# A change to a kernel

A Trainium2 kernel in Tile for eight cores. Each change is traced through the code before it is run; then its result is given, and at the end why.

## The inputs

From the reference program:

~~~python
kernel_name = 'mk_metaformer_d1_conv_nchw384_0df0a3'
~~~

The reference program's inputs, by name, type and shape, before any split over the cores:

~~~text
x: bfloat16 [8, 384, 32, 32]
L0_conv_qkv_w: bfloat16 [384, 1152]
L0_conv_qkv_b: bfloat16 [1152]
L0_conv_proj_w: bfloat16 [384, 384]
L0_conv_proj_b: bfloat16 [384]
L0_conv_mlp_w1: bfloat16 [2, 192]
L0_conv_mlp_b1: bfloat16 [192]
L0_conv_mlp_w2: bfloat16 [192, 8]
L0_conv_mlp_b2: bfloat16 [8]
L0_ffn_W1: bfloat16 [1536, 384]
L0_ffn_b1: bfloat16 [1536]
L0_ffn_W2: bfloat16 [384, 1536]
L0_ffn_b2: bfloat16 [384]
~~~

## The kernel

This version passes the check below. Lines that stand in the diff are not repeated here, as marked.

~~~python
from contextlib import ExitStack
import ml_dtypes
import numpy as np
import concourse.bass as bass
from concourse import mybir
from concourse.libnrt import PhysicalAddress, get_dma_mask_from_physical, logical_to_physical_core_id
F = mybir.dt.float32
B = mybir.dt.bfloat16
ACT = mybir.ActivationFunctionType
ALU = mybir.AluOpType
AX = mybir.AxisListType
ET = mybir.EngineType
LIM = 127.99999
SC = 48.0 ** -0.5
def input_shard_spec():
    return {"x": (("core_a", "core_b", "hbm"), None, None, None)}
def fl(ap):
# ... lines 18 to 24 stand in the diff
    x = ins["x"]
    qkv_w, qkv_b = ins["L0_conv_qkv_w"], ins["L0_conv_qkv_b"]
    proj_w, proj_b = ins["L0_conv_proj_w"], ins["L0_conv_proj_b"]
    mw1, mb1, mw2 = ins["L0_conv_mlp_w1"], ins["L0_conv_mlp_b1"], ins["L0_conv_mlp_w2"]
    W1, b1, W2, b2 = ins["L0_ffn_W1"], ins["L0_ffn_b1"], ins["L0_ffn_W2"], ins["L0_ffn_b2"]
    egrid = nc.dram_tensor("egrid", [8, 4032], B)
# ... lines 31 to 170 stand in the diff
                in_=proj_w[:, :].rearrange("(j e d) n -> e d j n", e=2, d=48)[hh])
        gm = c.tile([128, 2], F, name="gm")
# ... lines 173 to 232 stand in the diff
        ous = {}
        def norm_a(j, n, pv):
            ou = w.tile([128, 512], B, name="ou", tag="ou")
            nc.vector.tensor_copy(ou[:], pv[:])
            ous[j, n] = ou
        def norm_b(j, n):
            ou = ous[j, n]
            lp = psM.tile([128, 512], F, name="lp", tag="mi")
            for q in range(4):
                nc.tensor.matmul(lp[:, 2 * q:2 * q + 2], lhsT=ou[:, q * 128:(q + 1) * 128], rhs=sel[:],
# ... lines 243 to 264 stand in the diff
            nc.vector.tensor_reduce(nm2[:, 0:5], ps[:, 0:380].rearrange("p (g f) -> p g f", g=5), AX.X, ALU.add)
        def bin_scale(nm, cnt):
            nc.vector.tensor_scalar(nm[:], nm[:], 1.0 / cnt, None, op0=ALU.mult)
        def bin_apply(wt, g, gs, nm):
# ... lines 269 to 276 stand in the diff
            ps = psM.tile([128, 512], F, name="psp", tag="mi")
            sl = slice(n * 512, (n + 1) * 512)
            for j in range(4):
                nc.tensor.matmul(ps[:], lhsT=wp[:, j, m * 128:(m + 1) * 128], rhs=oT[j][:, sl],
                                 start=(j == 0), stop=(j == 3))
# ... lines 282 to 374 stand in the diff
            mx1 = c.tile([128, 1], F, name="mx1" + tag)
            nc.vector.tensor_reduce(mx1[:], mx[:], AX.X, ALU.max)
            tp = psM.tile([128, 512], F, name="tpg", tag="mi")
            nc.tensor.transpose(tp[0:1, 0:128], mx1[:], idf[:])
            g = c.tile([1, 4], F, name="g" + tag)
            nc.vector.tensor_reduce(g[:, 0:1], tp[0:1, 0:128], AX.X, ALU.max)
            nc.vector.tensor_scalar(g[:, 1:2], g[:, 0:1], 1e-5, 1.0 / 128.0, op0=ALU.add, op1=ALU.mult)
            nc.vector.reciprocal(g[:, 2:3], g[:, 1:2])
            gb = psM.tile([128, 512], F, name="gb", tag="mi")
            nc.tensor.matmul(gb[:, 0:1], lhsT=onesf[0:1, :], rhs=g[:, 2:3], start=True, stop=True)
            s = c.tile([128, 1], F, name="s" + tag)
            if mult is None:
                nc.vector.tensor_copy(s[:], gb[:, 0:1])
            else:
                nc.vector.tensor_tensor(s[:], gb[:, 0:1], mult[:], op=ALU.mult)
            return s
        y = lt.tile([128, 12, 1024], B, name="y")
        mx = c.tile([128, 24], F, name="mx")
# ... lines 393 to 399 stand in the diff
                                     start=(k == 0), stop=(k == 2))
# ... lines 401 to 410 stand in the diff
            for o in range(3):
                for n in range(2):
                    nc.tensor.matmul(accs(o, n), lhsT=w2t[:, m, o * 128:(o + 1) * 128], rhs=y[:, m, n * 512:(n + 1) * 512],
                                     start=(m == 0), stop=(m == 11))
        z = lt.tile([128, 3, 1024], F, name="z")
        mz = c.tile([128, 6], F, name="mz")
        for o in range(3):
            for n in range(2):
                sl = slice(n * 512, (n + 1) * 512)
                nc.scalar.activation(z[:, o, sl], accs(o, n), ACT.Identity, bias=b2f[:, o:o + 1])
                nc.vector.tensor_reduce(mz[:, 2 * o + n:2 * o + n + 1], z[:, o, sl], AX.X, ALU.max, apply_absolute_value=True)
        s2 = gscale(mz, msk, "2")
        ob = [c.tile([128, 1024], B, name=f"ob{o}") for o in range(3)]
        for o in range(3):
            nc.vector.tensor_scalar(z[:, o], z[:, o], s2[:, 0:1], LIM, op0=ALU.mult, op1=ALU.min)
            nc.vector.scalar_tensor_tensor(ob[o][:], in0=z[:, o], scalar=-LIM, in1=t[:, o], op0=ALU.max, op1=ALU.add)
        ev = [lt.tile([128, 8, 1024], B, name=f"ev{o}") for o in range(3)]
        with tc.collective(replica_groups=[list(range(8))], shared_outs=[e[:] for e in ev], sems=3) as cc:
            for arm in tc.SwitchCoreId([ET.Pool], n=512):
                r = arm.logical % 8
                dst = logical_to_physical_core_id(arm.logical - r, arm.node_id_4, trn_type="TRN2")
                pa = PhysicalAddress.from_phys(dst)
                mask = get_dma_mask_from_physical(arm.pa.phys, dst)
                total = 0
                for q in range(8):
                    pq = logical_to_physical_core_id(arm.logical - r + q, arm.node_id_4, trn_type="TRN2")
                    total += bin(get_dma_mask_from_physical(pq, dst)).count("1")
                for o in range(3):
                    cc.remote_dma(ev[o][:, r], ob[o][:], remote_sem=cc.sems[o], pid=pa.pnc, routing_id=pa.rid,
                                  dma_engine_mask=mask)
                if r == 0:
                    for o in range(3):
                        cc.wait_inc(cc.sems[o], total, acquire=[ev[o][:]])
        for k in tc.Switch({ET.SP: pid}, 8):
            if k == 0:
                for o in range(3):
                    for r in range(0, 8, 4):
                        nc.sync.dma_start(out=outs[0][r:r + 4, o * 128:(o + 1) * 128].rearrange("r p h w -> p r (h w)"),
                                          in_=ev[o][:, r:r + 4])
~~~

## The check

Each version is built for the chip and then run in the instruction-level simulator with its race detector on. The run must end, and the outputs must be finite and agree with the reference within bounds. A version can fail by a data race, a semaphore race, a deadlock, NaN or inf, wrong values, a read of memory that it has not written, or a refusal by the build. The simulator fills memory that was never written with NaN and refuses most reads of bytes that still belong to an earlier tile. Tile gives a tile its slot at its first write; tiles of one tag take their slots in the order in which the code first writes them, while other ready work may be reordered; a deadlock over slots is found when the kernel is built. The race detector takes semaphore waits and drains, with what follows from them, as order. Queue order serves between TensorE's matmuls and transposes, except in the row-tile case below; on another engine it does not order a compute instruction's write after an earlier compute instruction's read, whatever the distance. It also counts as data races, when nothing orders them, two engines on one PSUM bank and 32-partition quadrant, reads included; two matmuls from different row tiles of one tiling mode into one bank and quadrant; and two Pool instructions in which different Q7 cores both read or both write the same 16 partitions, the cores being counted from each operand's start partition. A wait on an engine's compute instruction covers its earlier compute instructions. Most reads of SBUF or PSUM bytes last written under another tensor's name are refused, padding included.

## Change 1, to the kernel above

~~~diff
--- before.py
+++ after.py
@@ -18,7 +18,7 @@
     return ap.rearrange("p a b -> p (a b)")
 def _consts():
     u, cc = np.meshgrid(31.0 - np.arange(63), 31.0 - np.arange(64), indexing="ij")
-    rel = np.stack([u.reshape(-1), cc.reshape(-1)]).astype(ml_dtypes.bfloat16)
+    rel = np.stack([u.reshape(-1), cc.reshape(-1), np.full(4032, 31.0)]).astype(ml_dtypes.bfloat16)
     return rel
 def kernel(tc, ins, outs):
     nc = tc.nc
@@ -31,140 +31,213 @@
     pidm = nc.inline_tensor(np.array([[1.0]] * 5 + [[0.0]] * 3, dtype=np.float32), "ffnmask")
     reld = nc.inline_tensor(_consts(), "reltab")
     idd = nc.inline_tensor(np.eye(128, dtype=np.float32), "ident")
+    idbd = nc.inline_tensor(np.eye(128).astype(ml_dtypes.bfloat16), "identb")
     pid = nc.sync.partition_id()
     with tc.sbuf_pool(name="c", bufs=1) as c, tc.sbuf_pool(name="w", bufs=2) as w, \
-            tc.psum_pool(name="s", bufs=2) as psS, tc.psum_pool(name="pv", bufs=2) as psV, \
-            tc.psum_pool(name="mi", bufs=2) as psM, ExitStack() as st:
+            tc.psum_pool(name="s", bufs=3) as psS, tc.psum_pool(name="pv", bufs=1) as psV, \
+            tc.psum_pool(name="mi", bufs=1) as psM, ExitStack() as st:
         early = st.enter_context(ExitStack())
         ep = early.enter_context(tc.sbuf_pool(name="early", bufs=1))
-        rel = ep.tile([2, 4032], B, name="rel")
-        nc.sync.dma_start(out=rel[:], in_=reld[:, :])
-        w1s = c.tile([2, 192], B, name="w1s")
-        nc.scalar.dma_start(out=w1s[:], in_=mw1[:, :])
-        mbb = c.tile([128, 2], B, name="mbb")
-        nc.scalar.dma_start(out=mbb[:, 0:1], in_=mb1[0:128].unsqueeze(1))
-        for e in range(2):
-            nc.scalar.dma_start(out=mbb[64 * e:64 * e + 64, 1:2], in_=mb1[128:192].unsqueeze(1))
+        ms = st.enter_context(tc.manual_schedule(
+            engines={ET.PE, ET.Activation, ET.DVE, ET.Pool, ET.SP}))
+        rel = ep.tile([3, 4032], B, name="rel")
+        nc.scalar.dma_start(out=rel[:], in_=reld[:, :])
+        w1s = c.tile([3, 192], B, name="w1s")
+        nc.scalar.dma_start(out=w1s[0:2], in_=mw1[:, :])
+        nc.scalar.dma_start(out=w1s[2:3], in_=mb1[:].unsqueeze(0))
+        nc.scalar.preload_act_table_set("gelu_and_others")
         xt = c.tile([128, 3, 1024], B, name="xt")
         xv = x[0].rearrange("(k p) h w -> p k (h w)", p=128)
         for n in range(2):
             nc.sync.dma_start(out=xt[:, :, n * 512:(n + 1) * 512], in_=xv[:, :, n * 512:(n + 1) * 512])
-        idf = c.tile([128, 128], F, name="idf")
-        nc.scalar.dma_start(out=idf[:], in_=idd[:, :])
-        wraw = c.tile([128, 3, 1152], B, name="wraw")
-        wqv = qkv_w[:, :].rearrange("(k p) n -> p k n", p=128)
-        nc.sync.dma_start(out=wraw[:], in_=wqv)
+        idb = c.tile([128, 128], B, name="idb")
+        nc.sync.dma_start(out=idb[:], in_=idbd[:, :])
         w2b = c.tile([128, 3, 8], B, name="w2b")
         nc.vector.memset(w2b[:], 0.0)
-        nc.scalar.dma_start(out=w2b[:, 0], in_=mw2[0:128, :])
-        nc.scalar.dma_start(out=w2b[0:64, 1], in_=mw2[128:192, :])
-        nc.scalar.dma_start(out=w2b[64:128, 2], in_=mw2[128:192, :])
-        bqb = c.tile([128, 4], B, name="bqb")
+        wraw = c.tile([128, 3, 1152], B, name="wraw")
+        nc.sync.dma_start(out=wraw[:], in_=qkv_w[:, :].rearrange("(k p) n -> p k n", p=128))
+        nc.sync.dma_start(out=w2b[:, 0], in_=mw2[0:128, :])
+        nc.sync.dma_start(out=w2b[0:64, 1], in_=mw2[128:192, :])
+        nc.sync.dma_start(out=w2b[64:128, 2], in_=mw2[128:192, :])
+        bqb = c.tile([128, 8], B, name="bqb")
         nc.vector.memset(bqb[:], 0.0)
         for hh in range(2):
-            nc.scalar.dma_start(
-                out=bqb[hh * 64:hh * 64 + 48, :],
+            nc.sync.dma_start(
+                out=bqb[hh * 64:hh * 64 + 48, 0:4],
                 in_=qkv_b[0:384].rearrange("(j e d) -> e d j", e=2, d=48)[hh])
-        bv = c.tile([1, 384], B, name="bv")
-        nc.scalar.dma_start(out=bv[:], in_=qkv_b[768:1152].unsqueeze(0))
-        small = c.tile([128, 18], B, name="small")
-        nc.scalar.dma_start(out=small[:, 0:3], in_=proj_b[:].rearrange("(k p) -> p k", p=128))
-        nc.scalar.dma_start(out=small[:, 3:6], in_=b2[:].rearrange("(k p) -> p k", p=128))
-        nc.scalar.dma_start(out=small[:, 6:18], in_=b1[:].rearrange("(k p) -> p k", p=128))
-        msk = c.tile([128, 1], F, name="msk")
-        nc.sync.dma_start(out=msk[:], in_=pidm[bass.ds(pid, 1), :].broadcast_to([128, 1]))
+        idf = c.tile([128, 128], F, name="idf")
+        nc.sync.dma_start(out=idf[:], in_=idd[:, :])
         w1t = c.tile([128, 3, 1536], B, name="w1t")
         nc.sync.dma_start_transpose(out=w1t[:], in_=W1[:, :])
         w2t = c.tile([128, 12, 384], B, name="w2t")
         nc.sync.dma_start_transpose(out=w2t[:], in_=W2[:, :])
+        for hh in range(2):
+            nc.sync.dma_start(
+                out=bqb[hh * 64:hh * 64 + 48, 4:8],
+                in_=qkv_b[768:1152].rearrange("(j e d) -> e d j", e=2, d=48)[hh])
+        small = c.tile([128, 18], B, name="small")
+        nc.sync.dma_start(out=small[:, 0:3], in_=proj_b[:].rearrange("(k p) -> p k", p=128))
+        nc.sync.dma_start(out=small[:, 3:6], in_=b2[:].rearrange("(k p) -> p k", p=128))
+        nc.sync.dma_start(out=small[:, 6:18], in_=b1[:].rearrange("(k p) -> p k", p=128))
+        msk = c.tile([128, 1], F, name="msk")
+        nc.sync.dma_start(out=msk[:], in_=pidm[bass.ds(pid, 1), :].broadcast_to([128, 1]))
         ones = c.tile([128, 128], B, name="ones")
         nc.vector.memset(ones[:], 1.0)
         onesf = c.tile([1, 128], F, name="onesf")
         nc.vector.memset(onesf[:], 1.0)
-        mbf = c.tile([128, 2], F, name="mbf")
-        nc.vector.tensor_copy(mbf[:], mbb[:])
+        mhalf = c.tile([128, 4], F, name="mhalf")
+        nc.vector.memset(mhalf[:], -0.5)
+        w2f = c.tile([128, 3, 32], F, name="w2f")
+        nc.vector.memset(w2f[:], 0.0)
+        qT = [c.tile([128, 1024], B, name=f"qT{j}") for j in range(4)]
+        kT = [c.tile([128, 1024], B, name=f"kT{j}") for j in range(4)]
+        vs = [c.tile([128, 8, 2, 64], B, name=f"vs{j}") for j in range(4)]
+        wqk = [c.tile([128, 3, 2, 2, 64], B, name=f"wqk{j}") for j in range(4)]
+        for j in range(4):
+            nc.vector.memset(wqk[j][:, :, :, :, 48:64], 0.0)
+            nc.vector.memset(vs[j][:, :, :, 48:64], 1.0)
+        wp = c.tile([128, 4, 384], B, name="wp")
+        nc.gpsimd.memset(wp[:], 0.0)
+        xn = c.tile([128, 3, 1024], B, name="xn", tag="xn")
         hidA = ep.tile([128, 4, 1008], F, name="hidA")
         hidB = ep.tile([128, 2, 1008], F, name="hidB")
-        for n in range(4):
+        def relmm(i):
             ps = psS.tile([128, 2, 512], F, name="ps", tag="s")
             for m in range(2):
-                nc.tensor.matmul(ps[:, m, 0:504], lhsT=w1s[:, 0:128],
-                                 rhs=rel[:, n * 1008 + m * 504:n * 1008 + m * 504 + 504], start=True, stop=True)
-            nc.scalar.activation(hidA[:, n].rearrange("p (m f) -> p m f", m=2),
-                                 ps[:, :, 0:504], ACT.Gelu, bias=mbf[:, 0:1], scale=1.0 / 31.0)
-        for n in range(2):
-            ps = psS.tile([128, 2, 512], F, name="ps", tag="s")
+                if i < 4:
+                    nc.tensor.matmul(ps[:, m, 0:504], lhsT=w1s[:, 0:128],
+                                     rhs=rel[:, i * 1008 + m * 504:i * 1008 + m * 504 + 504], start=True, stop=True)
+                else:
+                    for e in range(2):
+                        o = (2 * e + i - 4) * 1008 + m * 504
+                        nc.tensor.matmul(ps[64 * e:64 * e + 64, m, 0:504], lhsT=w1s[:, 128:192],
+                                         rhs=rel[:, o:o + 504], start=True, stop=True, skip_group_check=True)
+            dst = hidA[:, i] if i < 4 else hidB[:, i - 4]
+            nc.scalar.activation(dst.rearrange("p (m f) -> p m f", m=2), ps[:, :, 0:504], ACT.Gelu, scale=1.0 / 31.0)
+        gp = []
+        def gridmm(kc):
+            if not gp:
+                gp.append(psV.tile([128, 512], F, name="gp0", tag="pv"))
+                gp.append(psM.tile([128, 512], F, name="gp1", tag="mi"))
             for m in range(2):
-                for e in range(2):
-                    o = (2 * e + n) * 1008 + m * 504
-                    nc.tensor.matmul(ps[64 * e:64 * e + 64, m, 0:504], lhsT=w1s[:, 128:192],
-                                     rhs=rel[:, o:o + 504], start=True, stop=True, skip_group_check=True)
-            nc.scalar.activation(hidB[:, n].rearrange("p (m f) -> p m f", m=2),
-                                 ps[:, :, 0:504], ACT.Gelu, bias=mbf[:, 1:2], scale=1.0 / 31.0)
-        w2f = c.tile([128, 3, 32], F, name="w2f")
-        nc.vector.memset(w2f[:], 0.0)
-        nc.vector.tensor_copy(w2f[:, :, 0:8], w2b[:])
-        gp = [psV.tile([128, 512], F, name=f"gp{m}", tag="pv") for m in range(2)]
-        for m in range(2):
-            for kc in range(2):
                 for q in range(4):
                     hid = hidA[:, q] if kc == 0 else hidB[:, q % 2]
                     nc.tensor.matmul(gp[m][32 * q:32 * q + 32, 0:504], lhsT=w2f[:, 0 if kc == 0 else 1 + q // 2],
                                      rhs=hid[:, m * 504:m * 504 + 504],
                                      start=(kc == 0), stop=(kc == 1), skip_group_check=True)
-        nc.scalar.preload_act_table_set("natural_log_exp_and_others")
-        def ln_stats(src, n, eps, sq, tag):
-            sl = slice(n * 512, (n + 1) * 512)
-            mps = psM.tile([128, 512], F, name="mps", tag="mi")
-            vps = psM.tile([128, 512], F, name="vps", tag="mi")
-            for k in range(3):
-                nc.tensor.matmul(mps[:], lhsT=ones[:], rhs=src[:, k, sl], start=(k == 0), stop=(k == 2))
-            for k in range(3):
-                nc.tensor.matmul(vps[:], lhsT=ones[:], rhs=sq[:, k], start=(k == 0), stop=(k == 2))
-            mean = w.tile([128, 512], F, name="mean", tag="mean")
-            nc.vector.tensor_scalar(mean[:], mps[:], 1.0 / 384.0, None, op0=ALU.mult)
-            m2 = w.tile([128, 512], F, name="m2", tag="m2")
-            nc.vector.tensor_tensor(m2[:], mean[:], mean[:], op=ALU.mult)
-            var = w.tile([128, 512], F, name="var", tag="var")
-            nc.vector.scalar_tensor_tensor(var[:], in0=vps[:], scalar=1.0 / 384.0, in1=m2[:],
-                                           op0=ALU.mult, op1=ALU.subtract)
-            nc.vector.tensor_scalar(var[:], var[:], 0.0, eps, op0=ALU.max, op1=ALU.add)
-            nc.scalar.activation(var[:], var[:], ACT.Ln)
-            rs = w.tile([128, 512], B, name="rs", tag="rs")
-            nc.scalar.activation(rs[:], var[:], ACT.Exp, scale=-0.5)
-            return mean, rs
-        def ln_apply(src, dst, n, mean, rs):
-            sl = slice(n * 512, (n + 1) * 512)
-            d = w.tile([128, 3, 512], B, name="d", tag="d")
-            nc.vector.tensor_tensor(d[:], src[:, :, sl], mean[:].unsqueeze(1).broadcast_to([128, 3, 512]), op=ALU.subtract)
-            nc.vector.tensor_tensor(dst[:, :, sl], d[:], rs[:].unsqueeze(1).broadcast_to([128, 3, 512]), op=ALU.mult)
-        xn = c.tile([128, 3, 1024], B, name="xn", tag="xn")
-        sts = []
-        for n in range(2):
+        def ln_sq(src, n):
             sq = w.tile([128, 3, 512], B, name="sq", tag="sq")
             sl = slice(n * 512, (n + 1) * 512)
-            (nc.vector if n == 0 else nc.gpsimd).tensor_tensor(sq[:], xt[:, :, sl], xt[:, :, sl], op=ALU.mult)
-            sts.append(ln_stats(xt, n, 1e-6, sq, str(n)))
-        for n in range(2):
-            ln_apply(xt, xn, n, *sts[n])
-        wqk = [c.tile([128, 3, 2, 2, 64], B, name=f"wqk{j}") for j in range(4)]
-        for j in range(4):
-            nc.gpsimd.memset(wqk[j][:], 0.0)
+            nc.vector.tensor_tensor(sq[:], src[:, :, sl], src[:, :, sl], op=ALU.mult)
+            return sq
+        def ln_sum(src, n, sq, pool, tag):
+            ps = pool.tile([128, 512], F, name="lns", tag=tag)
+            for i in range(4):
+                for k in range(3):
+                    o = n * 512 + i * 128
+                    nc.tensor.matmul(ps[:, i:i + 1], lhsT=src[:, k, o:o + 128], rhs=ones[:, 0:1],
+                                     start=(k == 0), stop=(k == 2), skip_group_check=True)
+            for i in range(4):
+                for k in range(3):
+                    nc.tensor.matmul(ps[:, 4 + i:5 + i], lhsT=sq[:, k, i * 128:(i + 1) * 128], rhs=ones[:, 0:1],
+                                     start=(k == 0), stop=(k == 2), skip_group_check=True)
+            return ps
+        def ln_small(ps, eps):
+            s8 = w.tile([128, 8], F, name="s8", tag="s8")
+            nc.vector.tensor_scalar(s8[:], ps[:, 0:8], 1.0 / 384.0, None, op0=ALU.mult)
+            hl = w.tile([128, 12], B, name="hl", tag="hl")
+            nc.vector.tensor_copy(hl[:, 0:4], s8[:, 0:4])
+            nc.vector.tensor_tensor(hl[:, 4:8], s8[:, 0:4], hl[:, 0:4], op=ALU.subtract)
+            m2 = w.tile([128, 4], F, name="m2", tag="m2")
+            nc.vector.tensor_tensor(m2[:], s8[:, 0:4], s8[:, 0:4], op=ALU.mult)
+            var = w.tile([128, 4], F, name="var", tag="var")
+            nc.vector.tensor_tensor(var[:], s8[:, 4:8], m2[:], op=ALU.subtract)
+            nc.vector.tensor_scalar(var[:], var[:], 0.0, eps, op0=ALU.max, op1=ALU.add)
+            nc.gpsimd.tensor_tensor(hl[:, 8:12], var[:], mhalf[:], op=ALU.pow)
+            return hl
+        def bcol(ap):
+            return ap.broadcast_to([128, 128])
+        def ln_bm(hl, mb):
+            for i in range(4):
+                o = mb[:, i * 128:(i + 1) * 128]
+                nc.tensor.matmul(o, lhsT=bcol(hl[:, i:i + 1]), rhs=idb[:], start=True, stop=False, skip_group_check=True)
+                nc.tensor.matmul(o, lhsT=bcol(hl[:, 4 + i:5 + i]), rhs=idb[:], start=False, stop=True, skip_group_check=True)
+        def ln_br(hl, rb):
+            for i in range(4):
+                nc.tensor.matmul(rb[:, i * 128:(i + 1) * 128], lhsT=bcol(hl[:, 8 + i:9 + i]), rhs=idb[:],
+                                 start=True, stop=True, skip_group_check=True)
+        def ln_d(src, n, mb):
+            d = w.tile([128, 3, 512], B, name="d", tag="d")
+            nc.vector.tensor_tensor(d[:], src[:, :, n * 512:(n + 1) * 512], mb.unsqueeze(1).broadcast_to([128, 3, 512]),
+                                    op=ALU.subtract)
+            return d
+        def ln_r(rb, act):
+            rs = w.tile([128, 512], B, name="rs", tag="rs")
+            if act:
+                nc.scalar.activation(rs[:], rb, ACT.Copy)
+            else:
+                nc.vector.tensor_copy(rs[:], rb)
+            return rs
+        def ln_m(dst, n, d, rs):
+            nc.vector.tensor_tensor(dst[:, :, n * 512:(n + 1) * 512], d[:], rs[:].unsqueeze(1).broadcast_to([128, 3, 512]),
+                                    op=ALU.mult)
+        def wpad(j):
             for t in range(2):
                 nc.gpsimd.tensor_copy(wqk[j][:, :, t, :, 0:48],
                                       wraw[:, :, t * 384 + j * 96:t * 384 + j * 96 + 96].rearrange("p k (e d) -> p k e d", e=2))
+        def rev(n):
+            hi = 1023 - n * 512
+            lo = hi - 512
+            return slice(hi, lo if lo >= 0 else None, -1)
+        def qk_mm(j, t, n, ps):
+            for k in range(3):
+                nc.tensor.matmul(ps, lhsT=fl(wqk[j][:, k, t]), rhs=xn[:, k, n * 512:(n + 1) * 512],
+                                 start=(k == 0), stop=(k == 2))
+        warm = c.tile([128, 512], B, name="warm")
+        nc.vector.memset(warm[:], 1.0)
+        wps = psM.tile([128, 512], F, name="wps", tag="mi")
+        for i in range(6):
+            nc.tensor.matmul(wps[:], lhsT=ones[:], rhs=warm[:], start=True, stop=True)
         bqf = c.tile([128, 4], F, name="bqf")
-        nc.vector.tensor_copy(bqf[:], bqb[:])
+        relmm(0)
+        relmm(1)
+        relmm(2)
+        sq0 = ln_sq(xt, 0)
+        st0 = ln_sum(xt, 0, sq0, psM, "mi")
+        sq1 = ln_sq(xt, 1)
+        hl0 = ln_small(st0, 1e-6)
+        relmm(3)
+        st1 = ln_sum(xt, 1, sq1, psV, "pv")
+        relmm(4)
+        relmm(5)
+        mb0 = psS.tile([128, 2, 512], F, name="mb0", tag="s")
+        ln_bm(hl0, mb0[:, 0])
+        d0 = ln_d(xt, 0, mb0[:, 0])
+        ln_br(hl0, mb0[:, 1])
+        rs0 = ln_r(mb0[:, 1], False)
+        ln_m(xn, 0, d0, rs0)
+        wpad(0)
+        hl1 = ln_small(st1, 1e-6)
+        nc.vector.tensor_copy(bqf[:], bqb[:, 0:4])
+        nc.scalar.preload_act_table_set("natural_log_exp_and_others")
+        kq0 = psS.tile([128, 2, 512], F, name="kq0", tag="s")
+        qk_mm(0, 1, 0, kq0[:, 0])
+        nc.scalar.activation(kT[0][:, 0:512], kq0[:, 0], ACT.Copy)
+        qk_mm(0, 0, 0, kq0[:, 1])
+        nc.scalar.activation(qT[0][:, rev(0)], kq0[:, 1], ACT.Identity, bias=bqf[:, 0:1])
+        nc.vector.tensor_copy(w2f[:, :, 0:8], w2b[:])
+        mb1 = psS.tile([128, 2, 512], F, name="mb1", tag="s")
+        ln_bm(hl1, mb1[:, 0])
+        d1 = ln_d(xt, 1, mb1[:, 0])
+        ln_br(hl1, mb1[:, 1])
+        rs1 = ln_r(mb1[:, 1], False)
+        ln_m(xn, 1, d1, rs1)
+        gridmm(0)
+        gridmm(1)
+        for j in range(1, 4):
+            wpad(j)
         smf = c.tile([128, 18], F, name="smf")
-        nc.vector.tensor_copy(smf[:], small[:])
         pbf, b2f, b1f = smf[:, 0:3], smf[:, 3:6], smf[:, 6:18]
-        idb = c.tile([128, 128], B, name="idb")
-        nc.vector.tensor_copy(idb[:], idf[:])
-        sel = c.tile([128, 2], B, name="sel")
-        nc.vector.tensor_copy(sel[:, 0:1], idf[:, 48:49])
-        nc.vector.tensor_copy(sel[:, 1:2], idf[:, 112:113])
-        wp = c.tile([128, 4, 384], B, name="wp")
-        nc.gpsimd.memset(wp[:], 0.0)
         for hh in range(2):
             nc.sync.dma_start(
                 out=wp[hh * 64:hh * 64 + 48],
@@ -173,60 +246,53 @@
         for m in range(2):
             nc.vector.tensor_reduce(gm[:, m:m + 1], gp[m][:, 0:504], AX.X, ALU.max)
         nc.vector.tensor_tensor(gm[:, 0:1], gm[:, 0:1], gm[:, 1:2], op=ALU.max)
-        tp = psM.tile([128, 512], F, name="tp", tag="mi")
-        nc.tensor.transpose(tp[0:1, 0:128], gm[:, 0:1], idf[:])
-        gr = c.tile([1, 32], F, name="gr")
-        nc.vector.tensor_reduce(gr[:], tp[0:1, 0:128].rearrange("p (q h) -> p h q", q=4), AX.X, ALU.max)
-        gr4 = c.tile([1, 4, 32], F, name="gr4")
-        nc.vector.tensor_copy(gr4[:], gr[:].unsqueeze(1).broadcast_to([1, 4, 32]))
-        tp2 = psM.tile([128, 512], F, name="tp2", tag="mi")
-        nc.tensor.matmul(tp2[:, 0:1], lhsT=fl(gr4[:]), rhs=onesf[0:1, 0:1], start=True, stop=True)
-        nbias = c.tile([128, 1], F, name="nbias")
-        nc.vector.tensor_scalar(nbias[:], tp2[:, 0:1], -1.0, 66.0, op0=ALU.mult, op1=ALU.add)
-        eg = c.tile([128, 2, 504], B, name="eg")
-        for m in range(2):
-            nc.scalar.activation(eg[:, m], gp[m][:, 0:504], ACT.Exp, bias=nbias[:, 0:1])
-        for q in range(4):
-            nc.sync.dma_start(out=egrid[:, q * 1008:(q + 1) * 1008], in_=fl(eg[32 * q:32 * q + 8]))
         early.close()
         att = st.enter_context(ExitStack())
         ptp = att.enter_context(tc.sbuf_pool(name="pt", bufs=20, reuse_waits="tile"))
         ea = att.enter_context(tc.sbuf_pool(name="ea", bufs=1, reuse_waits="tile"))
         E = [ea.tile([128, 2, 60, 32], B, name=f"E{j}") for j in range(4)]
-        for h in range(8):
-            for a in range(4):
-                nc.sync.dma_start(out=E[h // 2][32 * a:32 * a + 32, h % 2],
-                                  in_=bass.AP(tensor=egrid, offset=h * 4032 + a * 64, ap=[[1, 32], [64, 60], [1, 32]]))
-        qT = [ea.tile([128, 1024], B, name=f"qT{j}") for j in range(4)]
-        kT = [ea.tile([128, 1024], B, name=f"kT{j}") for j in range(4)]
-        vs = [ea.tile([128, 8, 2, 64], B, name=f"vs{j}") for j in range(4)]
-        for j in range(4):
-            nc.gpsimd.memset(vs[j][:], 1.0)
-        def rev(n):
-            hi = 1023 - n * 512
-            lo = hi - 512
-            return slice(hi, lo if lo >= 0 else None, -1)
+        gr = c.tile([1, 32], F, name="gr")
+        gr4 = c.tile([1, 4, 32], F, name="gr4")
+        nbias = c.tile([128, 1], F, name="nbias")
+        eg = c.tile([128, 2, 504], B, name="eg")
+        def gmax():
+            tp = psS.tile([128, 2, 512], F, name="tp", tag="s")
+            nc.tensor.transpose(tp[0:1, 0, 0:128], gm[:, 0:1], idf[:])
+            nc.vector.tensor_reduce(gr[:], tp[0:1, 0, 0:128].rearrange("p (q h) -> p h q", q=4), AX.X, ALU.max)
+            nc.vector.tensor_copy(gr4[:], gr[:].unsqueeze(1).broadcast_to([1, 4, 32]))
+            nc.tensor.matmul(tp[:, 1, 0:1], lhsT=fl(gr4[:]), rhs=onesf[0:1, 0:1], start=True, stop=True)
+            nc.vector.tensor_scalar(nbias[:], tp[:, 1, 0:1], -1.0, 66.0, op0=ALU.mult, op1=ALU.add)
+        def egrid_exp():
+            for m in range(2):
+                nc.scalar.activation(eg[:, m], gp[m][:, 0:504], ACT.Exp, bias=nbias[:, 0:1])
+            for q in range(4):
+                nc.sync.dma_start(out=egrid[:, q * 1008:(q + 1) * 1008], in_=fl(eg[32 * q:32 * q + 8]))
+            for h in range(8):
+                for a in range(4):
+                    nc.sync.dma_start(out=E[h // 2][32 * a:32 * a + 32, h % 2],
+                                      in_=bass.AP(tensor=egrid, offset=h * 4032 + a * 64, ap=[[1, 32], [64, 60], [1, 32]]))
+        def kq1():
+            ps = psS.tile([128, 2, 512], F, name="kq1", tag="s")
+            qk_mm(0, 1, 1, ps[:, 0])
+            nc.vector.tensor_copy(kT[0][:, 512:1024], ps[:, 0])
+            qk_mm(0, 0, 1, ps[:, 1])
+            nc.vector.tensor_scalar(qT[0][:, rev(1)], ps[:, 1], bqf[:, 0:1], None, op0=ALU.add)
         def q_proj(j, n):
             ps = psM.tile([128, 512], F, name="psq", tag="mi")
-            for k in range(3):
-                nc.tensor.matmul(ps[:], lhsT=fl(wqk[j][:, k, 0]), rhs=xn[:, k, n * 512:(n + 1) * 512],
-                                 start=(k == 0), stop=(k == 2))
+            qk_mm(j, 0, n, ps[:])
             nc.vector.tensor_scalar(qT[j][:, rev(n)], ps[:], bqf[:, j:j + 1], None, op0=ALU.add)
         def k_proj(j, n):
             ps = psM.tile([128, 512], F, name="psk", tag="mi")
-            for k in range(3):
-                nc.tensor.matmul(ps[:], lhsT=fl(wqk[j][:, k, 1]), rhs=xn[:, k, n * 512:(n + 1) * 512],
-                                 start=(k == 0), stop=(k == 2))
+            qk_mm(j, 1, n, ps[:])
             nc.vector.tensor_copy(kT[j][:, n * 512:(n + 1) * 512], ps[:])
         def v_proj(j, n):
             ps = psM.tile([128, 512], F, name="psv", tag="mi")
             for i in range(4):
                 kt = 4 * n + i
-                o = ps[:, i * 96:(i + 1) * 96]
                 for k in range(3):
-                    nc.tensor.matmul(o, lhsT=xn[:, k, kt * 128:(kt + 1) * 128], rhs=wraw[:, k, 768 + j * 96:864 + j * 96],
-                                     start=(k == 0), stop=False)
-                nc.tensor.matmul(o, lhsT=ones[0:1, :], rhs=bv[:, j * 96:(j + 1) * 96], start=False, stop=True)
+                    nc.tensor.matmul(ps[:, i * 96:(i + 1) * 96], lhsT=xn[:, k, kt * 128:(kt + 1) * 128],
+                                     rhs=wraw[:, k, 768 + j * 96:864 + j * 96], start=(k == 0), stop=(k == 2),
+                                     skip_group_check=True)
             nc.vector.tensor_copy(vs[j][:, 4 * n:4 * n + 4, :, 0:48],
                                   ps[:, 0:384].rearrange("p (t e d) -> p t e d", t=4, e=2))
         oT = [c.tile([128, 1024], B, name=f"oT{j}") for j in range(4)]
@@ -243,22 +309,26 @@
                                  start=True, stop=True, skip_group_check=True)
             lr = w.tile([128, 8], F, name="lr", tag="lr")
             nc.vector.reciprocal(lr[:], lp[:, 0:8])
-            lb = w.tile([128, 4, 2, 64], B, name="lb", tag="lb")
-            nc.vector.tensor_copy(lb[:], lr[:].rearrange("p (q e) -> p q e", e=2).unsqueeze(3).broadcast_to([128, 4, 2, 64]))
+            lb = w.tile([128, 8], B, name="lb", tag="lb")
+            nc.vector.tensor_copy(lb[:], lr[:])
             ous[j, n] = (ou, lb)
         def norm_c(j, n):
             ou, lb = ous.pop((j, n))
             rb = psM.tile([128, 512], F, name="rb", tag="mi")
             for q in range(4):
-                nc.tensor.matmul(rb[:, q * 128:(q + 1) * 128], lhsT=fl(lb[:, q]), rhs=idb[:],
-                                 start=True, stop=True, skip_group_check=True)
+                for hh in range(2):
+                    nc.tensor.matmul(rb[64 * hh:64 * hh + 64, q * 128:(q + 1) * 128],
+                                     lhsT=lb[:, 2 * q + hh:2 * q + hh + 1].broadcast_to([128, 64]), rhs=idb[:],
+                                     start=True, stop=True, skip_group_check=True)
             nc.vector.tensor_tensor(oT[j][:, rev(1 - n)], rb[:], ou[:], op=ALU.mult)
-        def bin_mean1(g, nm1):
+        nm1 = c.tile([128, 5], F, name="nm1")
+        nm2 = c.tile([128, 5], F, name="nm2")
+        def bin_mean1(g):
             ps = psM.tile([128, 512], F, name="psb", tag="mi")
             for k in range(3):
                 nc.tensor.matmul(ps[:, 0:307], lhsT=ones[:], rhs=w1t[:, k, g * 307:(g + 1) * 307], start=(k == 0), stop=(k == 2))
             nc.vector.tensor_reduce(nm1[:, g:g + 1], ps[:, 0:307], AX.X, ALU.add)
-        def bin_mean2(nm2):
+        def bin_mean2():
             ps = psM.tile([128, 512], F, name="psb", tag="mi")
             for k in range(12):
                 nc.tensor.matmul(ps[:, 0:380], lhsT=ones[:], rhs=w2t[:, k, 0:380], start=(k == 0), stop=(k == 11))
@@ -269,8 +339,14 @@
             v = wt[:, :, g * gs:(g + 1) * gs]
             nc.vector.tensor_scalar(v, v, nm[:, g:g + 1], 1e30, op0=ALU.subtract, op1=ALU.mult)
             nc.vector.tensor_scalar(v, v, 1.0, -1.0, op0=ALU.min, op1=ALU.max)
-        nm1 = c.tile([128, 5], F, name="nm1")
-        nm2 = c.tile([128, 5], F, name="nm2")
+        def vbias():
+            ps = psM.tile([128, 512], F, name="psvb", tag="mi")
+            for m in range(3):
+                for j in range(4):
+                    nc.tensor.matmul(ps[:, m:m + 1], lhsT=wp[:, j, m * 128:(m + 1) * 128], rhs=bqb[:, 4 + j:5 + j],
+                                     start=(j == 0), stop=(j == 3), skip_group_check=True)
+            nc.vector.tensor_copy(smf[:], small[:])
+            nc.vector.tensor_tensor(pbf, pbf, ps[:, 0:3], op=ALU.add)
         t = c.tile([128, 3, 1024], B, name="t")
         tn = c.tile([128, 3, 1024], B, name="tn", tag="xn")
         def proj(n, m):
@@ -282,93 +358,117 @@
             nc.vector.scalar_tensor_tensor(t[:, m, sl], in0=ps[:], scalar=pbf[:, m:m + 1], in1=xt[:, m, sl],
                                            op0=ALU.add, op1=ALU.add)
         l2 = {}
-        def ln2_sq(n):
-            sq = w.tile([128, 3, 512], B, name="sq", tag="sq")
-            sl = slice(n * 512, (n + 1) * 512)
-            nc.vector.tensor_tensor(sq[:], t[:, :, sl], t[:, :, sl], op=ALU.mult)
-            l2[n] = sq
-        def ln2_stats(n):
-            l2[n] = ln_stats(t, n, 1e-5, l2[n], "t")
-        def ln2_apply(n):
-            ln_apply(t, tn, n, *l2[n])
+        def ln2_a(n):
+            sq = ln_sq(t, n)
+            st_ = ln_sum(t, n, sq, psM, "mi")
+            l2[n] = ln_small(st_, 1e-5)
+        def ln2_b(n):
+            mb = psM.tile([128, 512], F, name="mb2", tag="mi")
+            ln_bm(l2[n], mb[:])
+            d = ln_d(t, n, mb[:])
+            rb = psV.tile([128, 512], F, name="rb2", tag="pv")
+            ln_br(l2[n], rb[:])
+            rs = ln_r(rb[:], True)
+            ln_m(tn, n, d, rs)
         units = [(j, n, kt) for j in range(4) for n in range(2) for kt in range(8)]
         N = len(units)
+        C = N // 2
         fill = {}
         def at(step, f, *a):
             fill.setdefault(step, []).append((f, a))
+        at(0, kq1)
+        at(0, egrid_exp)
+        at(1, v_proj, 0, 0)
+        at(2, v_proj, 0, 1)
         for j in range(1, 4):
-            b0 = 16 * (j - 1)
-            for i, (f, n) in enumerate(((q_proj, 0), (k_proj, 0), (k_proj, 1), (q_proj, 1), (v_proj, 0), (v_proj, 1))):
-                at(b0 + (5 if j == 1 else 3) + 2 * i, f, j, n)
+            b0 = 8 * (j - 1)
+            for i, (f, n) in enumerate(((q_proj, 0), (k_proj, 0), (k_proj, 1), (v_proj, 0), (v_proj, 1), (q_proj, 1))):
+                at(b0 + (2 if j == 1 else 1) + i, f, j, n)
         for g in range(5):
-            at(17 + 2 * g, bin_mean1, g, nm1)
-        at(27, bin_scale, nm1, 307.0 * 384.0)
-        at(28, bin_mean2, nm2)
-        at(29, bin_scale, nm2, 76.0 * 1536.0)
+            at(4 + g, bin_mean1, g)
+        at(9, bin_scale, nm1, 307.0 * 384.0)
+        at(9, bin_mean2)
+        at(10, bin_scale, nm2, 76.0 * 1536.0)
+        at(11, vbias)
         for g in range(5):
-            at(34 + 2 * g, bin_apply, w1t, g, 307, nm1)
-            at(35 + 2 * g, bin_apply, w2t, g, 76, nm2)
-        with tc.manual_schedule(engines={ET.PE, ET.Activation, ET.DVE, ET.Pool}):
-            nc.vector.memset(w1t[:, :, 1535:1536], 0.0)
-            nc.vector.memset(w2t[:, :, 380:384], 0.0)
-            k_proj(0, 0)
-            q_proj(0, 0)
-            k_proj(0, 1)
-            q_proj(0, 1)
-            v_proj(0, 0)
-            v_proj(0, 1)
-            stile, ptile, pvt = {}, {}, {}
-            def qk(i):
-                j, n, kt = units[i]
-                s = psS.tile([128, 2, 512], F, name="s", tag="s")
-                qo = 512 * (1 - n)
-                for hh in range(2):
-                    r = slice(64 * hh, 64 * hh + 64)
-                    nc.tensor.matmul(s[:, hh], lhsT=kT[j][r, kt * 128:(kt + 1) * 128], rhs=qT[j][r, qo:qo + 512],
-                                     start=True, stop=True)
-                stile[i] = s
-            def soft(i):
-                j, n, kt = units[i]
-                p = ptp.tile([128, 2, 512], B, name="p")
-                nc.scalar.activation(p[:], stile.pop(i)[:], ACT.Exp, scale=SC)
-                ro = 4 * kt + 16 * (1 - n)
-                ew = E[j][:, :, ro:ro + 16].rearrange("p e a b -> p e (a b)")
-                (nc.gpsimd if i % 4 == 1 else nc.vector).tensor_tensor(p[:], p[:], ew, op=ALU.mult)
-                ptile[i] = p
-            def pvm(i):
-                j, n, kt = units[i]
-                if kt == 0:
-                    pvt[j, n] = psV.tile([128, 512], F, name="pv", tag="pv")
-                pv = pvt[j, n]
-                p = ptile.pop(i)
-                for hh in range(2):
-                    nc.tensor.matmul(pv[64 * hh:64 * hh + 64, :], lhsT=vs[j][:, kt, hh], rhs=p[:, hh],
-                                     start=(kt == 0), stop=(kt == 7), skip_group_check=True)
-            LAG = 6
-            qk(0)
-            for i in range(N + LAG + 8):
-                if i + 1 < N:
-                    qk(i + 1)
-                if i < N:
-                    soft(i)
-                if LAG <= i < N + LAG:
-                    pvm(i - LAG)
-                    j, n, kt = units[i - LAG]
+            at(12 + 2 * g, bin_apply, w1t, g, 307, nm1)
+            at(13 + 2 * g, bin_apply, w2t, g, 76, nm2)
+        stile, ptile, pvt = {}, {}, {}
+        def qk(i):
+            j, n, kt = units[i]
+            s = psS.tile([128, 2, 512], F, name="s", tag="s")
+            qo = 512 * (1 - n)
+            for hh in range(2):
+                r = slice(64 * hh, 64 * hh + 64)
+                nc.tensor.matmul(s[:, hh], lhsT=kT[j][r, kt * 128:(kt + 1) * 128], rhs=qT[j][r, qo:qo + 512],
+                                 start=True, stop=True)
+            stile[i] = s
+        def soft(i):
+            p = ptp.tile([128, 2, 512], B, name="p")
+            nc.scalar.activation(p[:], stile.pop(i)[:], ACT.Exp, scale=SC)
+            ptile[i] = p
+        def mult(i):
+            j, n, kt = units[i]
+            p = ptile[i]
+            ro = 4 * kt + 16 * (1 - n)
+            ew = E[j][:, :, ro:ro + 16].rearrange("p e a b -> p e (a b)")
+            (nc.gpsimd if i % 4 == 1 else nc.vector).tensor_tensor(p[:], p[:], ew, op=ALU.mult)
+        def pvm(i):
+            j, n, kt = units[i]
+            if kt == 0:
+                pvt[j, n] = psV.tile([128, 512], F, name="pv", tag="pv")
+            pv = pvt[j, n]
+            p = ptile.pop(i)
+            for hh in range(2):
+                nc.tensor.matmul(pv[64 * hh:64 * hh + 64, :], lhsT=vs[j][:, kt, hh], rhs=p[:, hh],
+                                 start=(kt == 0), stop=(kt == 7), skip_group_check=True)
+        LAG0 = 6
+        qk(0)
+        qk(1)
+        gmax()
+        nc.vector.memset(w1t[:, :, 1535:1536], 0.0)
+        nc.vector.memset(w2t[:, :, 380:384], 0.0)
+        sel = c.tile([128, 2], B, name="sel")
+        nc.vector.tensor_copy(sel[:, 0:1], idf[:, 48:49])
+        nc.vector.tensor_copy(sel[:, 1:2], idf[:, 112:113])
+        emitted = 0
+        cy = 0
+        while cy < C or emitted < N or fill:
+            if cy < C:
+                soft(2 * cy)
+                soft(2 * cy + 1)
+            fs = fill.pop(cy, [])
+            if cy == 0:
+                for f, a in fs:
+                    f(*a)
+                fs = []
+            if cy + 1 < C:
+                qk(2 * cy + 2)
+                qk(2 * cy + 3)
+            if cy % 2 == 1 and cy >= LAG0 - 1 and emitted < N:
+                nb = 2 if emitted + 8 <= 2 * cy - 2 else 1
+                if cy >= C:
+                    nb = 1
+                for _ in range(nb):
+                    for i in range(emitted, emitted + 4):
+                        pvm(i)
+                    emitted += 4
+                    j, n, kt = units[emitted - 1]
                     if kt == 7:
                         norm_a(j, n, pvt.pop((j, n)))
-                        at(i + 1, norm_b, j, n)
-                        at(i + 2, norm_c, j, n)
+                        at(cy + 1, norm_b, j, n)
+                        at(cy + 2, norm_c, j, n)
                         if j == 3:
                             for m in range(3):
-                                at(i + 3 + m, proj, n, m)
-                            at(i + 5, ln2_sq, n)
-                            at(i + 6, ln2_stats, n)
-                            at(i + 7, ln2_apply, n)
-                for f, a in fill.pop(i, []):
-                    f(*a)
-            for i in sorted(fill):
-                for f, a in fill[i]:
-                    f(*a)
+                                at(cy + 3, proj, n, m)
+                            at(cy + 4, ln2_a, n)
+                            at(cy + 5, ln2_b, n)
+            for f, a in fs:
+                f(*a)
+            if cy < C:
+                mult(2 * cy)
+                mult(2 * cy + 1)
+            cy += 1
         att.close()
         lt = st.enter_context(tc.sbuf_pool(name="late", bufs=1, reuse_waits="tile"))
         def gscale(mx, mult, tag):
@@ -393,7 +493,7 @@
         for n in range(2):
             sl = slice(n * 512, (n + 1) * 512)
             for m in range(12):
-                pool, tag = ((psS, "s"), (psV, "pv"), (psM, "mi"))[m % 3]
+                pool, tag = ((psS, "s"), (psS, "s"), (psS, "s"), (psV, "pv"), (psM, "mi"))[m % 5]
                 ps = pool.tile([128, 512], F, name="psf", tag=tag)
                 for k in range(3):
                     nc.tensor.matmul(ps[:], lhsT=w1t[:, k, m * 128:(m + 1) * 128], rhs=tn[:, k, sl],
@@ -401,10 +501,9 @@
                 nc.scalar.activation(y[:, m, sl], ps[:], ACT.Identity, bias=b1f[:, m:m + 1])
                 nc.vector.tensor_reduce(mx[:, 12 * n + m:12 * n + m + 1], y[:, m, sl], AX.X, ALU.max, apply_absolute_value=True)
         s1 = gscale(mx, None, "1")
-        acc = [psS.tile([128, 2, 512], F, name="acc0", tag="s"), psS.tile([128, 2, 512], F, name="acc1", tag="s")]
-        av = [psV.tile([128, 512], F, name="av0", tag="pv"), psV.tile([128, 512], F, name="av1", tag="pv")]
+        acc = [psS.tile([128, 2, 512], F, name=f"acc{o}", tag="s") for o in range(3)]
         def accs(o, n):
-            return acc[o][:, n] if o < 2 else av[n][:]
+            return acc[o][:, n]
         for m in range(12):
             nc.scalar.activation(y[:, m], y[:, m], ACT.Gelu, scale=s1[:, 0:1])
             nc.vector.tensor_scalar(y[:, m], y[:, m], LIM, None, op0=ALU.min)
~~~

### Trace

1. Hunks in order.
- `_consts` gains a third row of 31.0. `rel` becomes [3,4032] and `w1s` [3,192] with `mb1` in row 2. The Gelu biases `mbb`/`mbf` go.
- Pools `s`/`pv`/`mi` become bufs 3/1/1. `tc.manual_schedule` now opens early, lists SP too, and lasts until `st` closes.
- The `idf`, `w2b`, `bqb` and `small` loads move to SP. `idb` is loaded, `bqb` is widened to 8 columns, and `bv` goes.
- `qT`, `kT`, `vs` move from `ea` to `c`. The pads of `wqk` and `vs` are memset alone.
- LayerNorm is rewritten with token-major sums, a Pool `pow`, and broadcast matmuls with `idb`.
- `gp` lives in `pv` and `mi`. `gmax`, `egrid_exp` and `kq1` are new functions.
- `norm_b`/`norm_c` use an 8-column `lb`. `vbias` folds the V bias into `pbf`.
- The attention loop runs two units per cycle, with pvm in batches of four.
- The FFN uses five PSUM slots, and `acc` is three `s` tiles.

2. PSUM space. An `s` tile is 2*512*4 = 4096 bytes, two banks. Three of them take 6 banks, `pv` takes 1 and `mi` 1: 8 of 8.

3. SBUF space. In `c`: `xt` 6144, `wraw` 6912, `w1t`+`w2t` 18432, `qT`+`kT`+`vs` 24576, `wqk` 6144, `wp` 3072, `xn`/`tn` 6144, `oT` 8192, `t` 6144, `ob` 6144, `eg` 2016, and about 5000 of small tiles: near 98.9 KB. `w` holds two each of `sq` 3072, `d` 3072, `rs` 1024, `ou` 1024 and crumbs: about 16.8 KB. The late pool is 24576+12288+49152 = 86016. The total is about 201.7 KB against about 208 KiB (212,992 bytes), some 11 KB spare. The attention phase (40960+30720) is smaller. It fits.

4. Relative MLP. K=3 gives 31*b, and `scale=1.0 / 31.0` restores b exactly enough. Row 2 of `w1s` is written by its own DMA before `relmm(0)`. All these matmuls sit in row tile 0, and the two halves of `hidB` are different column tiles of different quadrants. `gridmm(0)` starts four quadrants of each bank, and `gridmm(1)` accumulates. Does a start in another quadrant clear the bits? The Trainium skill's PSUM page makes the zero region bank times written quadrants, and M=32 writes one, so the sums survive.

5. LayerNorm layout. `ln_sum` uses `lhsT=src[:, k, o:o+128]` and a one-column rhs, so column i holds sums for tokens o..o+127 by partition. Each later `start` clears the bank's bits, but the earlier columns are finished and keep their data. `ln_bm` computes sum_k hl[k,i]*I[k,n] = hl[n,i] on every partition; hi and lo are start/stop on the same columns back to back, so the add holds. `pow` with -0.5 gives the reciprocal root; `mhalf` is fully memset and all operands are SBUF, as Pool needs. `ln_d` has one PSUM input, as VectorE allows. `hl` columns 0:8 come from DVE and 8:12 from Pool, all before the matmuls that read them.

6. Slots of `mi` and `pv` before attention. `mi`: `wps`, `st0` (read by `ln_small(st0)`), then `gp1`. `pv`: `st1` (read by `ln_small(st1)`), then `gp0`. Does any tile need these slots before `egrid_exp` reads `gp`? `gmax` and `kq1` use `s`, and the first `mi` user is `v_proj(0,0)` at cycle 1. `egrid_exp` runs at cycle 0: no cycle here.

7. Slots of `s`. In order: six rel tiles, `mb0`, `kq0`, `mb1`, s0, s1, `tp`, `kq1`. `kq1` takes s0's slot, and `soft(0)` is issued before the cycle 0 fills. s2 and s3 follow `soft(1)` and `gmax`. Each later pair follows the softs of the pair before. Closed.

8. First reads in attention. `qk(0)` reads `qT[0]` columns 512:1024; `rev(0)` covers 1023 down to 512, written from `kq0`. `kT[0][:, 512:]` is first read at unit 4, after `kq1`. For j=1, q/k arrive at cycles 2, 3, 4 and `qk(16)` is at cycle 7; q(1,1) at 7 precedes unit 24 at cycle 11. For j=3, fills run over cycles 17..22 and `qk(48)` is at 23. `vs[0]` is written at cycles 1 and 2, and pvm begins at 5.

9. pvm batches by hand. Cycle 5: 0+8 <= 8, so two batches, units 0..7; `mult` has covered up to 9. Cycle 7: 8+8 <= 12 is false, one batch, to 12. Thereafter four per odd cycle: 16 at 9, 36 at 19, 56 at 29, 60 at 31, 64 at 33. At 33 the last unit read is 63, and cycle 31 multiplied it. No `p` is read before its product.

10. `p` slots (20). At cycle 20, unit 41 needs pvm(21) done; 36 are emitted. At cycle 31, unit 63 needs pvm(43); 56 are emitted. Free.

11. The riskiest slot: `rb2` in `pv` with bufs 1. `norm_a(3,0)` is at cycle 29, so `ln2_b(0)` is at 34. The `pv` tile of (3,1) opens at 31; does it close before 34? Cycle 33 emits units 60..63 and calls `norm_a(3,1)`, which copies it out. `rb2` follows one cycle later. For n=1, `ln2_b` is at 38 with no pv tile left. No deadlock. The while condition keeps running until `fill` is empty.

12. `mi` during attention: each function (`lp`, `rb`, `psp`, `lns`, `mb2`) writes and finishes its reads before the next traced one. `gscale` reads `tp` before writing `gb`.

13. V bias. Softmax weights sum to 1, so adding W^T bv to `pbf` is equal. `bqb[:, 4:8]` follows the 64-row head layout of `wp`, and pad rows are zero in both. `vbias` at cycle 11 precedes `proj` at 32 and the FFN reads of `b1f`, `b2f`. The `vs` pads hold 1.0 from memset, so column 48 still gives the row sum that `sel` picks.

14. Pads: `wpad` fills 0:48 for both t, and memset fills 48:64, so `fl(wqk[j][:, k, t])` is all written. `norm_c` writes 64-column halves, K=128, in distinct quadrants; all of `rb` is written.

15. Bank sharing between engines: `kq0`, `mb0`, `tp` split their uses by bank; DVE's `gm` reduce and ACT's Exp on `gp` are ordered through `gm`, `gr`, `nbias`. `qk` puts row tiles 0 and 64 in two banks.

16. Late part: `acc` is three two-bank tiles, `accs` gives one bank per group, and `xn` is last read at cycle 22, before `tn` at 34. The collective and both switches now lie inside the manual schedule, with SP listed; the Trainium skill does not say how that is treated, and no printed line breaks.

17. Weighing: no place stays open. The riskiest new access is `rb2` in the one-slot `pv`, closed by `norm_a` at cycle 33 before `ln2_b(0)` at 34. The forecast is that the version passes, with some doubt over the schedule's scope.

Verdict before the run: it passes the check (chance of passing: 77 in 100).

### Result

The version passed the check.

## Why change 1 passed

A near version read memory that it had not written, or went out of bounds:

~~~text
concourse.bass_interp.WorkerFailure: Worker process crashed during simulation: 1 (exit code 1), 2 (exit code 1), 3 (exit code 1), 4 (exit code 1), 5 (exit code 1), 6 (exit code 1), 7 (exit code 1), 8 (exit code 1)
Worker 1 raised RuntimeError: Attempt to read data for sbuf tensor E0_391 (id: 60) accessed memory that's uninitialized
(The other workers' errors are in this exception's `raised`, and on stderr.)
~~~

From that version to this one:

~~~diff
--- before.py
+++ after.py
@@ -378,5 +378,5 @@
             fill.setdefault(step, []).append((f, a))
         at(0, kq1)
-        at(1, egrid_exp)
+        at(0, egrid_exp)
         at(1, v_proj, 0, 0)
         at(2, v_proj, 0, 1)
~~~

The easiest break was the first read of `E`. In the loop, `mult(2 * cy)` runs at the end of every cycle with `cy < C` and reads `E[j]`, so `mult(0)` and `mult(1)` read `E[0]` in cycle 0. `E[0]` is filled only by the SP DMAs inside `egrid_exp`. Every cycle runs its fills before its `mult` calls, cycle 0 through the branch `if cy == 0:`, so the line `at(0, egrid_exp)` puts those writes first in the code; Tile then makes the reads wait for them.

The near version differs only in `at(1, egrid_exp)`. There cycle 0 issues `soft`, `kq1`, `qk`, then both products, and the loads come a cycle later. A read traced before its writer cannot wait for it, so it met bytes never written: "sbuf tensor E0_391 (id: 60) accessed memory that's uninitialized". The message names the tensor, not the instruction; by the code, `mult(0)` and `mult(1)` are the only reads of `E[0]` traced before its loads. The deciding rule, writer before reader in traced order, follows from the code and the message.

On a chip. No chip run of this version is shown, and a pass in the simulator leaves that open.

The trace in hindsight. The forecast was right, but the trace did not test the place that decides it. Step 6 comes closest: it notes that `egrid_exp` "runs at cycle 0", only to clear the `pv` and `mi` slots, and step 8 checks first reads of `qT`, `kT` and `vs` but not of `E`. Step 17's "no place stays open" therefore overstates: `mult(0)` on `E[0]` was open, and it is closed by `at(0, egrid_exp)` before `mult`. The recounted numbers hold: 36 units emitted at cycle 19, 64 at 33, `rb2` at 34, eight PSUM banks. The pass settles step 16's doubt about the schedule's scope, which had rested on no printed line.

To carry over. When a producer is moved into a table of steps inside a software-pipelined loop, place it against the first consumer in the same trip, not only against slot reuse: list every tile the first trip reads and find its writer earlier in traced order.
